# A change to a kernel

A Trainium2 kernel in raw Bass. Each change is traced through the code before it is run; then its result is given, and at the end why.

## The inputs

From the reference program:

~~~python
kernel_name = 'mk_macaron_d1_jaxref_r4_fe6fb5'
~~~

The reference program's inputs, by name, type and shape:

~~~text
L0_attn_u: float32 [2, 1024, 512]
L0_attn_W_in: float32 [2320, 512]
L0_attn_conv_w: float32 [1280, 1, 4]
L0_attn_conv_b: float32 [1280]
L0_attn_dt_bias: float32 [16]
L0_attn_A_log: float32 [16]
L0_attn_D: float32 [16]
L0_attn_norm_w: float32 [1024]
L0_attn_W_out: float32 [512, 1024]
L0_ffn_W_router: float32 [512, 8]
L0_ffn_We_gate: float32 [8, 512, 352]
L0_ffn_We_up: float32 [8, 512, 352]
L0_ffn_We_down: float32 [8, 352, 512]
L0_ffn_Ws_gate: float32 [512, 704]
L0_ffn_Ws_up: float32 [512, 704]
L0_ffn_Ws_down: float32 [704, 512]
~~~

## The kernel

This version passes the check below. Parts that the changes do not touch are left out, as marked.

~~~python
import concourse.bass as bass
from concourse import mybir
P = 128
D = 512
KD = D // P
TOK = 2048
NT = TOK // P
NB = 4
TB = NT // NB
BATCH = 2
BPB = NB // BATCH
TPB = NT // BATCH
NE = 8
FE = 352
NS = 2
# ... lines 16 to 21 left out
SJ = NS * NB // 2
# ... lines 23 to 29 left out
TILES = [(2 * BIG + t // 3, 1) if t % 3 == 2 else (2 * (t - t // 3), 2) for t in range(NTL)]
STEPS = [(j, a) for j, (_, count) in enumerate(TILES) for a in range(count)]
assert len(STEPS) == SLOTS and sorted(s + a for s, c in TILES for a in range(c)) == list(range(SLOTS))
# ... lines 33 to 43 left out
NF = len(FCH)
HEADS = 16
HD = 64
DI = HEADS * HD
KI = DI // P
NCH = 10
TAPS = 4
# ... lines 51 to 61 stand in the diff
class Chain:
    def __init__(self, eng, sem):
        self.eng, self.sem, self.count, self.turn = eng, sem, 0, 0
    def mark(self, ins):
        ins.then_inc(self.sem, 1)
        self.count += 1
    def join(self):
        self.eng.wait_ge(self.sem, self.turn + self.count)
    def step(self, ins):
        self.mark(ins)
        self.join()
    def enter(self, i, per_turn):
        self.turn, self.start, self.per_turn = i * per_turn, self.count, per_turn
    def leave(self, turns):
        assert self.count - self.start == self.per_turn, self.count - self.start
        self.count += (turns - 1) * self.per_turn
        self.turn = 0
# ... lines 79 to 84 stand in the diff
    def sb(name, shape, dt=F):
        return nc.alloc_sbuf_tensor(name, shape, dt)
    def sem(name):
        return nc.alloc_semaphore(name)
    def each(ap, n):
        return ap.rearrange("p (a o) -> p a o", o=1).broadcast_to([P, ap.shape[1], n])
    def some(ap, n):
        return ap.rearrange("p (o a) -> p o a", o=1).broadcast_to([P, n, ap.shape[1]])
    X = sb("X", [P, NT, D])
    ident = sb("ident", [P, P])
# ... lines 95 to 113 left out
    r_sum = sb("r_sum", [P, NT, NE], B16)
# ... lines 115 to 122 left out
    stri_b = sb("stri_b", [P, P], B16)
    cw = sb("cw", [P, NCH, TAPS + 1])
    hp = sb("hp", [P, 3 * HEADS])
    nw = sb("nw", [P, KI])
    negA = sb("negA", [P, HEADS])
    tri = sb("tri", [P, P])
# ... lines 129 to 135 stand in the diff
        def place(name, shape, dt=F):
            size = {F: 4, R: 4, U32: 4, B16: 2, F16: 2}[dt]
            for n in shape[1:]:
# ... lines 139 to 147 left out
    d_lo[0] = ff("d_lo0", [P, NF, D], R)
# ... lines 149 to 153 left out
    d_hi = ff("d_hi", [P, 2, NF, D], R)
    for m in range(1, RING):
        d_lo[m] = ff(f"d_lo{m}", [P, NF, D], R)
# ... lines 157 to 160 left out
    gate = ff("gate", [P, 2, D])
    hT = ff("hT", [P, 2, NF, D], R)
    xn = ff("xn", [P, NT, D])
    xs0 = ff("xs0", [P, 2, KD, D], R)
    xs1 = ff("xs1", [P, 2, KD, D], R)
    xs = [xs0, xs1]
    xn_at, xs0_at, xs1_at = (t[:].tensor.manual_sbuf_range[0] for t in (xn, xs0, xs1))
# ... lines 168 to 177 left out
    assert r_out[:].tensor.manual_sbuf_range[1] <= r_idx[:].tensor.manual_sbuf_range[0]
    assert r_in[:].tensor.manual_sbuf_range[1] <= r_cmp[:].tensor.manual_sbuf_range[0]
    oh_lo = nc.alloc_sbuf_tensor_at("oh_lo", [P, OHB, OHN, P], F16, offset=r_a[:].tensor.manual_sbuf_range[0])
    oh_hi = nc.alloc_sbuf_tensor_at("oh_hi", [P, OHB, OHN, SLOTS], F16, offset=oh_lo[:].tensor.manual_sbuf_range[1])
    assert oh_hi[:].tensor.manual_sbuf_range[1] <= 229376
    XG = 6
    xg = nc.alloc_sbuf_tensor_at("xg", [P, XG, D], F, offset=xn_at)
    yg = nc.alloc_sbuf_tensor_at("yg", [P, 2, TOPK, D], F, offset=xn_at + 8 * D * 2)
    ys = nc.alloc_sbuf_tensor_at("ys", [P, 2, 2, D], F, offset=xs0_at)
    xgT = nc.alloc_sbuf_tensor_at("xgT", [P, 2, 2, KD, P], R, offset=xs0_at + 8 * D * 2)
    mx = placer(arena)
    NQ = TB * HEADS
    zs = mx("zs", [P, TB, DI])
    wo = mx("wo", [P, 2, KI, D], R)
    xc = mx("xc", [P, NCH, D])
    y = mx("y", [P, 2, DI])
    L = mx("L", [P, HEADS, P])
    GB = mx("GB", [P, 2 * P])
    Bt = GB[:, P:2 * P]
    xdt = mx("xdt", [P, DI])
    xw = mx("xw", [P, DI])
    xD = mx("xD", [P, DI])
    dtT = xD[0:HEADS, 0:D]
    ysq = mx("ysq", [P, DI], B16)
    d_x = mx("d_x", [P, NQ])
    d_e = mx("d_e", [P, NQ])
    d_z = mx("d_z", [P, NQ])
    d_q = mx("d_q", [P, NQ])
    d_p = mx("d_p", [P, NQ])
    dts = mx("dts", [P, NQ])
    d_a = mx("d_a", [P, NQ])
    ncs = mx("ncs", [P, NQ])
    w_raw = mx("w_raw", [P, 2, KD, WU])
    S = mx("S", [P, 2, DI])
    acc = mx("acc", [P, 2, D])
    xn_m = acc
    yT = mx("yT", [P, 2, KI, P], R)
    wdt_raw = mx("wdt_raw", [P, KD, HEADS])
    wdt = mx("wdt", [P, 2, KD, HEADS], R)
    halo = mx("halo", [P, NCH, TAPS - 1])
    ssq = mx("ssq", [P, 2])
    rs = mx("rs", [P, 2])
    aparts = mx("aparts", [P, 3, NQ], B16)
# ... lines 221 to 226 stand in the diff
    pre = mx_x("pre", [P, 2, TAPS - 1 + D])
    place_of = lambda t: t[:].tensor.manual_sbuf_range
# ... lines 229 to 235 stand in the diff
    s_x = [sem(f"s_x{b}") for b in range(NB)]
    s_const = sem("s_const")
# ... lines 238 to 244 left out
    s_bf = sem("s_bf")
# ... lines 246 to 307 left out
    m_raw = [sem(f"m_raw{q}") for q in range(2)]
    m_whi = sem("m_whi")
    m_wlo = sem("m_wlo")
    m_cp = sem("m_cp")
    m_pre = sem("m_pre")
# ... lines 313 to 317 left out
    m_dx = sem("m_dx")
    m_de = sem("m_de")
    m_ap = sem("m_ap")
    m_cs = sem("m_cs")
    m_ncs = sem("m_ncs")
# ... lines 323 to 329 stand in the diff
    m_Bt = sem("m_Bt")
    m_xdt = sem("m_xdt")
    m_xD = sem("m_xD")
    m_xw = sem("m_xw")
    m_C = sem("m_C")
    m_yc = sem("m_yc")
    m_yd = sem("m_yd")
    m_M = sem("m_M")
    m_D = sem("m_D")
    m_Sd = sem("m_Sd")
    m_S = sem("m_S")
    m_E = sem("m_E")
    m_yi = sem("m_yi")
    m_yg = sem("m_yg")
    m_sq = sem("m_sq")
    m_rs = sem("m_rs")
    m_F = sem("m_F")
    m_yhi = sem("m_yhi")
    m_ylo = sem("m_ylo")
    m_out = sem("m_out")
    m_res = sem("m_res")
# ... lines 351 to 361 left out
    def wait_residual(eng, k):
# ... lines 363 to 366 left out
        elif k:
            eng.wait_ge(m_res, nm * NT)
    def loop_waits(eng, i):
        def after(s, n, each_turn, unit=1):
            if n <= 0:
                return
            eng.wait_ge(s, (i * each_turn + n) * unit)
        def settle(*sems):
            for s, each_turn in sems:
                eng.wait_ge(s, i * each_turn + each_turn)
        return after, settle
    block = nc.Block()
    with block:
        @block.sync
        def _(sp):
            def load_x(b):
                sp.dma_start(X[:, b * TB:(b + 1) * TB, :], x[:, b * TB:(b + 1) * TB, :]).then_inc(s_x[b], 16)
            load_x(0)
            for dst, src in ((wr, w_router), (cw, conv), (hp, heads), (nw, norm_w)):
                sp.dma_start(dst[:], src).then_inc(s_const, 16)
            def ffn(k):
                nf, nm = phase_counts(k)
                def load_piece(piece, e, s):
                    ds = bass.ds(e, 1)
                    to, arrived = raw_at[piece][s % RING][:], f_raw[piece][s % RING]
                    if piece == 0:
                        sp.dma_start(to, w_gate[ds].rearrange("o p c n -> p (o c) n")).then_inc(arrived, 16)
                    elif piece == 1:
                        sp.dma_start(to, w_up[ds].rearrange("o p c n -> p (o c) n")).then_inc(arrived, 16)
# ... lines 396 to 400 left out
                def used(piece, s):
                    if s < NS:
                        if piece < 2:
                            sp.wait_ge(f_gu, (nf * JOBS + (s + 1) * SJ // NS) * NF)
                        else:
                            sp.wait_ge(f_dn, (nf * 2 * SJ + (s + 1) * SJ // NS) * TB)
                    else:
                        sp.wait_ge((e_g, e_u, t_dn)[piece], nf * SLOTS + LAST[s - NS] + 1)
                def load(piece, s):
# ... lines 410 to 415 left out
                    else:
                        first, count = TILES[s - NS]
                        at = first + count - 1
                        load_piece(piece, sp.value_load(slot_e[0:1, at:at + 1], min_val=0, max_val=NE - 1), s)
                for piece in range(3):
                    if k and piece < 2:
                        sp.wait_ge(m_yg, nm * NT - 2 + piece)
                    elif k:
                        wait_residual(sp, k)
# ... lines 425 to 432 left out
                for b in range(NB):
                    sp.wait_ge(n_xn, nf * NT + (b + 1) * TB)
                    sp.dma_start(token_x[b * TB * P:(b + 1) * TB * P, :].rearrange("(a p) n -> p a n", p=P),
                                 xn[:, b * TB:(b + 1) * TB]).then_inc(d_xn, 16)
                sp.wait_ge(n_slot, 2 * (nf + 1))
# ... lines 438 to 440 left out
            def mixer(k):
                nf, _ = phase_counts(k)
                sp.wait_ge(t_dn, nf * SLOTS)
                sp.wait_ge(t_tp, nf * SLOTS)
                sp.wait_ge(b_tp, nf * 2 * TB)
                sp.dma_start(zs[:], w_out.rearrange("a p k n -> p a (k n)")).then_inc(m_wo_raw, 16)
# ... lines 447 to 461 stand in the diff
            shared, routed = nf * 2 * SJ * TB, nf * TOPK * NT
            def store(first, tiles):
                sp.dma_start(out[:, first:first + tiles, :], X[:, first:first + tiles, :]).then_inc(s_out, 16)
            sp.wait_ge(f_acc, shared - SJ * TB)
            for b in range(2):
                sp.wait_ge(g_add, routed - TOPK * (NT - (b + 1) * TB))
                store(b * TB, TB)
            sp.wait_ge(g_add, routed)
            sp.wait_ge(f_acc, shared - TB)
            store((2 + SECOND[2]) * TB, TB)
            for a in range(TB):
                sp.wait_ge(f_acc, shared - TB + a + 1)
                store((2 + SECOND[3]) * TB + a, 1)
            sp.wait_ge(s_out, (3 + TB) * 16)
        @block.gpsimd
        def _(pool):
            own = Chain(pool, c_pool)
            slot_rows = lambda c: bass.IndirectOffsetOnAxis(ap=slots[:, c:c + 1], axis=0)
# ... lines 480 to 489 left out
            own.mark(pool.memset(ident[:], 0.0))
            own.mark(pool.memset(tri[:], 1.0))
# ... lines 492 to 501 left out
            def ffn(k):
# ... lines 503 to 510 left out
                for b in range(NB):
                    if b or not nm:
                        pool.wait_ge(n_var, nf * NB + b + 1 - nm)
# ... lines 514 to 526 left out
                pool.wait_ge(d_xn, (nf + 1) * NB * 16)
# ... lines 528 to 546 left out
            def mixer(k):
# ... lines 548 to 552 left out
                pool.tensor_tensor(w_hl[:, 0, 1], w_raw[:, 0], w_hl[:, 0, 0].bitcast(F), ALU.subtract).then_inc(m_wlo, 1)
                for piece in range(2):
                    pool.wait_ge(m_wo_hi, piece + 1)
                    pool.tensor_tensor(wo[:, 1, 2 * piece:2 * piece + 2], zs[:, piece].rearrange("p (k n) -> p k n", k=2),
                                       wo[:, 0, 2 * piece:2 * piece + 2].bitcast(F), ALU.subtract).then_inc(m_wo_lo0, 1)
                pool.wait_ge(g_add, nf * TOPK * NT)
                def turn(i):
                    after, settle = loop_waits(pool, i)
                    pool.tensor_tensor(S[:, 0], zero[:].broadcast_to([P, DI]), zero[:].broadcast_to([P, DI]), ALU.add)\
                        .then_inc(m_zero, 1)
                    def unit_lo(w):
                        after(m_whi, w + 1, BPB * NWU)
                        pool.tensor_tensor(w_hl[:, w % 2, 1], w_raw[:, w % 2], w_hl[:, w % 2, 0].bitcast(F),
                                           ALU.subtract).then_inc(m_wlo, 1)
                    def rms(n):
# ... lines 568 to 571 left out
                        pool.tensor_tensor(rs[:, it], rs[:, it], mhalf[:, 0:1], ALU.pow).then_inc(m_rs, 1)
                    for j in range(BPB):
# ... lines 574 to 578 left out
                        for q in range(TB):
# ... lines 580 to 592 left out
                            pool.tensor_tensor(xw[:].rearrange("p (h d) -> p h d", d=HD),
                                               xdt[:].rearrange("p (h d) -> p h d", d=HD),
                                               each(wd[:, hq], HD), ALU.mult).then_inc(m_xw, 1)
# ... lines 596 to 599 left out
                            pool.tensor_tensor(y[:, n % 2], y[:, n % 2], xD[:], ALU.add).then_inc(m_yd, 1)
                            after(m_yi, n + 1, TPB)
                            after(m_z, 8 * (j + 1), 8 * BPB)
                            pool.tensor_tensor(y[:, n % 2], y[:, n % 2], zs[:, q], ALU.mult).then_inc(m_yg, 1)
# ... lines 604 to 612 left out
        def _(act):
# ... lines 614 to 616 left out
            def split_hi(dst, src, signal):
                act.activation(dst, src, ACT.Copy).then_inc(signal, 1)
            def norm_w_out(chunks):
                act.wait_ge(m_wo_raw, 16)
                for c in chunks:
                    w = zs[:, c // 2, c % 2 * D:(c % 2 + 1) * D]
                    act.activation(w, w, ACT.Copy, scale=nw[:, c:c + 1]).then_inc(m_wo_n, 1)
# ... lines 624 to 626 left out
            def ffn(k):
# ... lines 628 to 639 left out
                def x_copy(t):
# ... lines 641 to 644 left out
                    act.activation(tmpT[t % 2][:], bank[5 + t % 3][:], ACT.Copy).then_inc(n_cp, 1)
# ... lines 646 to 672 left out
                def result(n):
                    j, a = STEPS[n]
                    first, count = TILES[j]
# ... lines 676 to 679 left out
                    act.activation(ys[:, q, a], bank[Y + n % 2][:], ACT.Copy).then_inc(t_y, 1)
# ... lines 681 to 689 left out
                for job in range(SJ):
# ... lines 691 to 702 left out
                    if job == 0:
                        act.wait_ge(n_sh, nf + 1)
                        act.activation(r_b[:], r_a[:], ACT.Exp).then_inc(n_ex, 1)
# ... lines 706 to 740 left out
            def mixer(k):
# ... lines 742 to 744 left out
                act.wait_ge(m_raw[0], 16)
# ... lines 746 to 748 left out
                def turn(i):
                    after, settle = loop_waits(act, i)
# ... lines 751 to 759 left out
                    def conv_in(n, c):
# ... lines 761 to 765 left out
                        act.activation(acc[:, c % 2], b[:], ACT.Identity, bias=cw[:, c, TAPS:TAPS + 1],
                                       scale=cw[:, c, TAPS - 1:TAPS]).then_inc(m_pre, 1)
# ... lines 768 to 770 left out
                    def y_hi(n):
                        for half in range(2):
                            after(m_F, 2 * n + half + 1, 2 * TPB)
                            after(m_out, n, TPB)
                            split_hi(yT[:, 0, 4 * half:4 * half + 4],
                                     bank[6 + half][:].rearrange("p (c t) -> p c t", c=4), m_yhi)
                    def squares(n):
                        after(m_yg, n + 1, TPB)
                        after(m_rs, n - 1, TPB)
                        after(m_sq, n, TPB)
                        act.activation(ysq[:], y[:, n % 2], ACT.Square, accum_out=ssq[:, n % 2:n % 2 + 1]).then_inc(m_sq, 1)
                    for j in range(BPB):
                        for u in range(NWU):
                            w = j * NWU + u
                            unit_hi(w + 1)
                            if u < 5:
                                for c in (2 * u, 2 * u + 1):
                                    n = j * NCH + c
                                    conv_in(n, c)
                                    if c == 1:
                                        after(m_D, j * TB, TPB)
# ... lines 792 to 796 left out
                                if u == 1:
                                    after(m_dtT, j + 1, BPB)
                                    after(m_yd, j * TB, TPB)
                                    act.activation(dtT, bank[3][0:HEADS, :], ACT.Copy).then_inc(m_dtc, 1)
# ... lines 801 to 818 stand in the diff
                        act.activation(ecs[:], cs, ACT.Exp)
                        act.activation(dec[:], tot, ACT.Exp)
                        act.activation(wd[:], d_p[:], ACT.Exp).then_inc(m_dec, 1)
# ... lines 822 to 838 stand in the diff
                                squares(n - 1)
                            act.wait_ge(l_tp, i * TPB + (n + TB + 1))
                            split_hi(xb[:, 0, :, q * P:(q + 1) * P], bank[3][:].rearrange("p (c t) -> p c t", c=KD), l_hi)
# ... lines 842 to 848 stand in the diff
                with act.Fori(0, BATCH) as i:
                    turn(i)
            for k, what in enumerate(PLAN):
                (ffn if what == "ffn" else mixer)(k)
        @block.vector
        def _(dve):
            own = Chain(dve, c_dve)
# ... lines 856 to 865 left out
            def ln_scale(dst, xt, s):
                return dve.tensor_scalar(dst, xt, mv[:, s, 0:1], rstd[:, s:s + 1], ALU.subtract, ALU.mult)
            def lo_half(hl_lo, value, hl_hi, signal):
                dve.tensor_tensor(hl_lo, value, hl_hi.bitcast(F), ALU.subtract).then_inc(signal, 1)
            def ffn(k):
# ... lines 871 to 878 left out
                def block_scale(b):
                    if b or not nm:
                        dve.wait_ge(n_rstd, nf * NB + b + 1 - nm)
# ... lines 882 to 890 left out
                def shift_logits():
# ... lines 892 to 894 left out
                    dve.tensor_tensor(r_a[:], logits, each(r_1[:], NE), ALU.subtract).then_inc(n_sh, 1)
                def choose():
# ... lines 897 to 912 left out
                    dve.tensor_tensor(r_sum[:], r_msk[:, 0:NT], r_msk[:, NT:2 * NT], ALU.add).then_inc(n_msk, 1)
# ... lines 914 to 971 left out
                def one_hots(group):
                    buf = group % OHB
                    if group >= OHB:
                        dve.wait_ge(n_place_g, nf * (GROUPS - 1) + group - OHB + 1)
# ... lines 976 to 1009 left out
                def add_routed(t):
                    dve.wait_ge(g_y[t % 2], (nf * NT // 2 + t // 2 + 1) * TOPK * 16)
                    for slot in range(TOPK):
                        residual_written()
                        dve.scalar_tensor_tensor(X[:, t, :], yg[:, t % 2, slot], r_val[:, slot, t:t + 1], X[:, t, :],
                                                 ALU.mult, ALU.add).then_inc(g_add, 1)
# ... lines 1016 to 1091 left out
                for job in range(SJ):
                    v = (SJ + job) * NF + 1
                    to_mixer = job == SJ - 1 and PLAN[k + 1:k + 2] == ("mixer",)
                    for c in range(NF):
# ... lines 1096 to 1108 left out
                        first = (job * NF + c - 2) * 2
# ... lines 1110 to 1116 left out
            def mixer(k):
                nf, nm = phase_counts(k)
                wait_residual(dve, k)
                def turn(i):
                    after, settle = loop_waits(dve, i)
# ... lines 1122 to 1129 left out
                    def residual(n):
# ... lines 1131 to 1133 left out
                        dve.scalar_tensor_tensor(xt, bank[2][:], rs[:, n % 2:n % 2 + 1], xt,
                                                 ALU.mult, ALU.add).then_inc(m_res, 1)
                    for j in range(BPB):
# ... lines 1137 to 1150 left out
                        def softplus():
                            three = lambda t: t[:].rearrange("p (q h) -> p q h", h=HEADS)
                            after(m_dtp, j + 1, BPB)
                            own.step(dve.tensor_tensor(three(d_x), bank[2][:, 0:NQ].rearrange("p (q h) -> p q h", h=HEADS),
                                                       some(hp[:, 0:HEADS], TB), ALU.add))
                            own.step(dve.tensor_scalar(d_q[:], d_x[:], -1.0, None, ALU.mult))
                            dve.tensor_tensor(d_z[:], d_x[:], d_q[:], ALU.min).then_inc(m_dx, 1)
                        def log1p():
                            three = lambda t: t[:].rearrange("p (q h) -> p q h", h=HEADS)
                            after(m_de, j + 1, BPB)
                            own.step(dve.tensor_scalar(d_q[:], d_e[:], 2.0, None, ALU.add))
                            own.step(dve.reciprocal(d_p[:], d_q[:]))
                            own.step(dve.tensor_tensor(d_z[:], d_e[:], d_p[:], ALU.mult))
                            own.step(dve.tensor_tensor(d_q[:], d_z[:], d_z[:], ALU.mult))
                            own.step(dve.tensor_scalar(d_p[:], d_q[:], LOG1P[-1], None, ALU.mult))
                            for c in reversed(LOG1P[:-1]):
                                own.step(dve.scalar_tensor_tensor(d_p[:], d_p[:], c, d_q[:], ALU.add, ALU.mult))
                            own.step(dve.scalar_tensor_tensor(d_p[:], d_p[:], 1.0, d_z[:], ALU.add, ALU.mult))
                            own.step(dve.tensor_scalar(d_x[:], d_x[:], 0.0, None, ALU.max))
                            own.step(dve.scalar_tensor_tensor(dts[:], d_p[:], 2.0, d_x[:], ALU.mult, ALU.add))
                            own.step(dve.tensor_tensor(three(d_a), three(dts), some(negA[:], TB), ALU.mult))
                            own.step(dve.tensor_scalar(d_a[:], d_a[:], -1.0, DECAY_FLOOR, ALU.mult, ALU.max))
                            own.step(dve.tensor_copy(aparts[:, 0], d_a[:]))
                            own.step(dve.tensor_tensor(d_q[:], d_a[:], aparts[:, 0], ALU.subtract))
                            own.step(dve.tensor_copy(aparts[:, 1], d_q[:]))
                            own.step(dve.tensor_tensor(d_a[:], d_q[:], aparts[:, 1], ALU.subtract))
                            dve.tensor_copy(aparts[:, 2], d_a[:]).then_inc(m_ap, 1)
                        for c in range(NCH):
# ... lines 1179 to 1181 left out
                            if j and c == 3:
                                residual(j * TB - 1)
                            if c == NCH - 3:
                                softplus()
                        log1p()
                        after(m_cs, j + 1, BPB)
                        own.step(dve.tensor_scalar(ncs[:], bank[2][:, NQ:2 * NQ], -1.0, None, ALU.mult))
                        dve.tensor_tensor(d_p[:], bank[2][:, 2 * NQ:3 * NQ], ncs[:], ALU.add).then_inc(m_ncs, 1)
                        for q in range(TB):
                            n = j * TB + q
                            hq = slice(q * HEADS, (q + 1) * HEADS)
                            HB = HEADS // 2
                            nxt = i * TPB + (n + TB)
                            if j == BPB - 1:
# ... lines 1196 to 1207 stand in the diff
                                if half == 0:
                                    own.mark(ins)
                            ins.then_inc(m_xdt, 1)
                            if q >= 1:
                                y_lo(n - 1)
                            after(m_yd, n, TPB)
                            for half in range(2):
                                hs = slice(half * DI // 2, (half + 1) * DI // 2)
                                ins = dve.tensor_tensor(heads_of(xD[:, hs]), heads_of(bank[4 + half][:]),
                                                        each(hp[:, 2 * HEADS + half * HB:2 * HEADS + (half + 1) * HB], HD),
                                                        ALU.mult)
                                if half == 0:
                                    own.mark(ins)
                            ins.then_inc(m_xD, 1)
# ... lines 1222 to 1232 stand in the diff
                            after(m_dec, j + 1, BPB)
                            after(m_F, 2 * (n - 1), 2 * TPB)
                            after(m_sq, n - 1, TPB)
                            for half in range(2):
                                hs = slice(half * DI // 2, (half + 1) * DI // 2)
                                ins = dve.tensor_tensor(heads_of(y[:, n % 2, hs]), heads_of(bank[6 + half][:]),
                                                        each(ecs[:, q * HEADS + half * HB:q * HEADS + (half + 1) * HB], HD),
# ... lines 1240 to 1246 left out
                            after(m_D, n + 1, TPB)
                            after(m_Sd, n + 1, TPB)
# ... lines 1249 to 1255 stand in the diff
                            dve.tensor_tensor(y[:, n % 2, DI // 2:DI], y[:, n % 2, DI // 2:DI], bank[7][:], ALU.add)\
# ... lines 1257 to 1263 stand in the diff
                    lo_half(wo[:, 1, 2 * piece:2 * piece + 2], zs[:, piece].rearrange("p (k n) -> p k n", k=2),
                            wo[:, 0, 2 * piece:2 * piece + 2], m_wo_lo1)
                dve.wait_ge(m_wdt_hi, 1)
                lo_half(wdt[:, 1], wdt_raw[:], wdt[:, 0], m_wdt_lo)
                own_steps = 2 * TB + NCH * (TAPS - 2) + 2 + 21 + 1 + TB * 5
                with dve.Fori(0, BATCH) as i:
                    own.enter(i, BPB * own_steps + NCH * (2 * BPB - 1))
                    turn(i)
                own.leave(BATCH)
            dve.wait_ge(s_ready, READY)
# ... lines 1274 to 1281 stand in the diff
        def _(pe):
            pe.wait_ge(s_ready, READY)
            pe.wait_ge(s_bf, 1)
            pe.wait_ge(s_const, 64)
            pe.matmul(bank[0][:, 0:P], ones_b[:], tri_b[:], start=True, stop=True)
            pe.matmul(bank[0][:, P:P + NT], tri_b[:], ones_b[:, 0:NT], start=True, stop=True).then_inc(s_iota, 1)
            def ffn(k):
# ... lines 1289 to 1291 left out
                def transpose(bk, src, signal):
                    for c in range(KD):
                        ins = pe.transpose(bank[bk][:, c * P:(c + 1) * P], src[:, c * P:(c + 1) * P], ident[:])
# ... lines 1295 to 1352 left out
                def row(n, bk):
                    pe.wait_ge(t_xg[n % XG], (nf * len(range(n % XG, SLOTS, XG)) + n // XG + 1) * 16)
                    transpose(bk, xg[:, n % XG], t_tp)
                def place(part):
                    for group in GROUPS_AT[part // 2] if part % 2 else ():
                        if group == 0:
                            pe.wait_ge(f_acc, n_acc + PLACE_JOB * TB)
                        pe.wait_ge(n_oh, nf * GROUPS + group + 1)
# ... lines 1361 to 1363 left out
                        ins.then_inc(n_place if group == GROUPS - 1 else n_place_g, 1)
# ... lines 1365 to 1490 left out
            def mixer(k):
                def turn(i):
                    after, settle = loop_waits(pe, i)
                    def y_features(n):
                        after(m_yg, n + 1, TPB)
                        for half in range(2):
                            for c in range(4):
                                ins = pe.transpose(bank[6 + half][:, c * P:(c + 1) * P],
                                                   y[:, n % 2, (4 * half + c) * P:(4 * half + c + 1) * P], ident[:])
                            ins.then_inc(m_F, 1)
                    def project(n):
# ... lines 1502 to 1505 left out
                        after(m_res, n, TPB)
                        m = 0
                        for half in range(2):
                            after(m_ylo, 2 * n + half + 1, 2 * TPB)
                            for c in range(4 * half, 4 * half + 4):
                                for hy, hw in HALVES:
                                    ins = pe.matmul(bank[2][:], yT[:, hy, c], wo[:, hw, c],
# ... lines 1513 to 1518 stand in the diff
                            w = j * NWU + u
                            after(m_wlo, w + 1, BPB * NWU)
                            wt = w_hl[:, w % 2]
                            if u < 5:
# ... lines 1523 to 1529 stand in the diff
                                    m = 0
                                    for kc in range(KD):
# ... lines 1532 to 1540 left out
                                if u == 1:
                                    pe.wait_ge(m_wdt_lo, 1)
                                    for m, (kc, (hw, hx)) in enumerate([(c, h) for c in range(KD) for h in HALVES]):
                                        ins = pe.matmul(bank[3][0:HEADS, :], wdt[:, hw, kc], xb[:, hx, kc],
                                                        start=(m == 0), stop=(m == 3 * KD - 1))
                                    ins.then_inc(m_dtT, 1)
                                if u == 2:
                                    after(m_dtc, j + 1, BPB)
                                    after(m_res, j * TB, TPB)
                                    for q in range(TB):
                                        ins = pe.matmul(bank[2][:, q * HEADS:(q + 1) * HEADS], dtT[:, q * P:(q + 1) * P],
# ... lines 1552 to 1557 stand in the diff
                                        wait_residual(pe, k)
                                        after(m_ylo, 2 * j * TB, 2 * TPB)
                                        after(m_yi, j * TB, TPB)
                                    else:
                                        after(m_z, n - 1, 8 * BPB)
                                    for q in (2 * half, 2 * half + 1):
                                        m = 0
                                        for kc in range(KD):
                                            for hx, hw in HALVES:
                                                ins = pe.matmul(bank[6 + half][:, (q % 2) * WU:(q % 2 + 1) * WU],
                                                                xb[:, hx, kc, q * P:(q + 1) * P], wt[:, hw, kc],
# ... lines 1569 to 1600 stand in the diff
                            after(m_dtc, j + 1, BPB)
                            pe.wait_ge(l_lo, i * TPB + (n + TB))
                            pe.matmul(bank[3][:, 0:P], xc[:, 0, tt], xc[:, 1, tt], start=True, stop=True)
                            pe.transpose(bank[3][:, P:2 * P], xc[:, 0, tt], ident[:]).then_inc(m_G, 1)
                            after(m_S, n, TPB)
                            for half in range(2):
                                for c in range(4):
# ... lines 1608 to 1618 stand in the diff
                            after(m_ylo, 2 * n, 2 * TPB)
                            if q == 0:
                                after(m_z, 8 * (j + 1), 8 * BPB)
                            for half in range(2):
                                ins = pe.matmul(bank[6 + half][:], xc[:, 1, tt], S[:, n % 2, half * 512:(half + 1) * 512],
                                                start=True, stop=True)
# ... lines 1625 to 1630 stand in the diff
                            ins.then_inc(l_tp, 1)
                            after(m_xw, n + 1, TPB)
                            after(m_xD, n + 1, TPB)
                            for half in range(2):
                                ins = pe.matmul(bank[4 + half][:], Bt, xw[:, half * 512:(half + 1) * 512],
                                                start=True, stop=True)
                            ins.then_inc(m_D, 1)
                            after(m_yc, n + 1, TPB)
                            for g in range(HG):
                                after(m_M, HG * n + g + 1, HG * TPB)
# ... lines 1641 to 1650 stand in the diff
            for k, what in enumerate(PLAN):
                (ffn if what == "ffn" else mixer)(k)
def arrange(inputs):
# ... lines 1654 to 1658 left out
    def experts(routed, shared):
        half = shared.shape[1] // NS
        return np.concatenate([routed, shared.reshape(D, NS, half).transpose(1, 0, 2)])
    x = a["L0_attn_u"].reshape(NT, P, D).transpose(1, 0, 2)
    w_in = a["L0_attn_W_in"].T
    units = np.concatenate([w_in[:, 2 * DI:2 * DI + 2 * P], w_in[:, DI:2 * DI], w_in[:, :DI]], axis=1)
    units = by_rows(units.reshape(D, NWU, WU).transpose(1, 0, 2))
    taps = np.concatenate([a["L0_attn_conv_w"].reshape(-1, TAPS), a["L0_attn_conv_b"][:, None]], axis=1)
    taps = np.concatenate([taps[DI:], taps[:DI]]).reshape(NCH, P, TAPS + 1).transpose(1, 0, 2)
    heads = np.concatenate([a["L0_attn_dt_bias"], a["L0_attn_A_log"], a["L0_attn_D"]])
    w_out = by_rows(a["L0_attn_W_out"].T)
    return {
# ... lines 1671 to 1674 left out
        "w_down": np.concatenate([a["L0_ffn_We_down"], a["L0_ffn_Ws_down"].reshape(NS, FE, D)]),
        "w_in": units,
        "w_dt": by_rows(w_in[:, 2 * DI + 2 * P:]),
        "conv": taps,
        "heads": np.broadcast_to(heads, (P, heads.size)),
# ... lines 1680 to 1696 left out
~~~

## The check

Each version is built for the chip and then run in the instruction-level simulator with its race detector on. The run must end, and the outputs must be finite and agree with the reference within bounds. A version can fail by a data race, a semaphore race, a deadlock, NaN or inf, wrong values, a read of memory that it has not written, or a refusal by the build. The simulator fills memory that was never written with NaN and refuses most reads of bytes that still belong to an earlier tile.

## Change 1, to the kernel above

~~~diff
--- before.py
+++ after.py
@@ -51,11 +51,11 @@
 WU = 256
 NWU = 9
 HG = 4
+CS_UNIT = 7
 GH = HEADS // HG
 EPS = 1e-5
 ROUTE = 0.5
 DECAY_FLOOR = -120.0
-MASKED = -30000.0
 HALVES = [(0, 0), (0, 1), (1, 0)]
 LOG1P = [1.0 / (2 * k + 1) for k in range(1, 9)]
 PLAN = ("ffn", "mixer", "ffn")
@@ -79,6 +79,7 @@
 def program(nc, x, w_router, w_gate, w_up, w_down, w_in, w_dt, conv, heads, norm_w, w_out, out):
     token_x = nc.dram_tensor("token_x", (TOK, D), mybir.dt.float32, kind="Internal").ap()
     routed_y = nc.dram_tensor("routed_y", (SLOTS * P, D), mybir.dt.float32, kind="Internal").ap()
+    cs_rows = nc.dram_tensor("cs_rows", (TB * HEADS, P), mybir.dt.float32, kind="Internal").ap()
     F, R, B16, U32 = mybir.dt.float32, mybir.dt.float32r, mybir.dt.bfloat16, mybir.dt.uint32
     F16 = mybir.dt.float16
     ACT, ALU, AX = mybir.ActivationFunctionType, mybir.AluOpType, mybir.AxisListType
@@ -129,7 +130,6 @@
     tri_b = sb("tri_b", [P, P], B16)
     ones_b = sb("ones_b", [P, P], B16)
     ident_b = sb("ident_b", [P, P], B16)
-    mask_b = sb("mask_b", [P, P], B16)
     arena = nc.sbuf_base
     def placer(start):
         at = [(start + 63) // 64 * 64]
@@ -221,6 +221,7 @@
     ecs = mx("ecs", [P, NQ])
     dec = mx("dec", [P, NQ])
     wd = mx("wd", [P, NQ])
+    csT = mx("csT", [P, P])
     xb = xs0
     mx_x = placer(xs1_at)
     w_hl = mx_x("w_hl", [P, 2, 2, KD, WU], R)
@@ -229,7 +230,7 @@
     assert place_of(zs)[1] <= place_of(d_lo[0])[1] and place_of(wo)[1] <= place_of(u_hi)[1]
     assert place_of(w_raw)[0] == place_of(xg)[0] and place_of(w_raw)[1] <= place_of(yg)[0]
     assert place_of(acc)[0] >= place_of(yg)[1] and place_of(xgT)[1] <= xs1_at
-    assert place_of(wdt_raw)[0] >= xn_at + 3 * TB * D * 4 and place_of(wd)[1] <= xs0_at
+    assert place_of(wdt_raw)[0] >= xn_at + 3 * TB * D * 4 and place_of(csT)[1] <= xs0_at
     assert place_of(g_lo[0])[1] <= place_of(zs)[0] + 2 * DI * 4 and place_of(u_lo[0])[1] <= place_of(zs)[0] + 3 * DI * 4
     assert place_of(w_hl) == place_of(xs1)
     bank = [nc.alloc_psum_tensor(f"bank{i}", [P, 512], F) for i in range(8)]
@@ -323,7 +324,10 @@
     m_dec = sem("m_dec")
     m_zp = sem("m_zp")
     m_z = sem("m_z")
-    m_B = sem("m_B")
+    m_csT = sem("m_csT")
+    m_rows = sem("m_rows")
+    m_Lraw = [sem(f"m_Lraw{g}") for g in range(HG)]
+    m_Gm = sem("m_Gm")
     m_L = sem("m_L")
     m_G = sem("m_G")
     m_xt = sem("m_xt")
@@ -447,15 +451,28 @@
                 for j in range(2):
                     sp.dma_start(w_raw[:, j], w_in[j]).then_inc(m_raw[j], 16)
                 sp.dma_start(wdt_raw[:], w_dt).then_inc(m_wdt, 16)
-                with sp.Fori(0, BPB * NWU - 1) as i:
-                    for q in range(2):
-                        w = i * 2 + 2 + q
-                        sp.wait_ge(m_wlo, w - 1)
-                        u = sp.snap(w % NWU)
-                        sp.dma_start(w_raw[:, q], w_in[bass.ds(u, 1), :, :, :].rearrange("o p c n -> p (o c) n"))\
-                            .then_inc(m_raw[q], 16)
-                sp.wait_ge(m_wlo, BATCH * BPB * NWU - 1)
-                sp.dma_start(w_raw[:, 0], w_in[0]).then_inc(m_raw[0], 16)
+                def unit(w):
+                    sp.wait_ge(m_wlo, w - 1)
+                    sp.dma_start(w_raw[:, w % 2], w_in[w % NWU]).then_inc(m_raw[w % 2], 16)
+                def decay_rows(n):
+                    for g in range(HG):
+                        if n:
+                            sp.wait_ge(m_E, HG * (n - 1) + g + 1)
+                        first = n % TB * HEADS + g * GH
+                        row = cs_rows[first:first + GH, :].rearrange("(o r) n -> o (r n)", o=1)
+                        sp.dma_start(L[:, g * GH:(g + 1) * GH].rearrange("p h t -> p (h t)"),
+                                     row.broadcast_to([P, GH * P])).then_inc(m_Lraw[g], 16)
+                for b in range(NB):
+                    for u in range(NWU):
+                        if u == NWU - 1:
+                            sp.wait_ge(m_csT, b + 1)
+                            sp.dma_start(cs_rows, csT[0:NQ, :]).then_inc(m_rows, 16)
+                        w = b * NWU + u + 2
+                        if w <= NB * NWU:
+                            unit(w)
+                    sp.wait_ge(m_rows, (b + 1) * 16)
+                    for q in range(TB):
+                        decay_rows(b * TB + q)
             for k, what in enumerate(PLAN):
                 (ffn if what == "ffn" else mixer)(k)
             nf, _ = phase_counts(len(PLAN))
@@ -801,18 +818,21 @@
                             else:
                                 if u == 5:
                                     conv_out(j * NCH + NCH - 1, NCH - 1)
+                                    after(m_dx, j + 1, BPB)
+                                    act.activation(d_e[:], d_z[:], ACT.Exp).then_inc(m_de, 1)
                                     act.wait_ge(m_wo_lo0, 2)
                                     act.wait_ge(m_wo_lo1, 2)
                                     after(m_yg, j * TB, TPB)
+                                if u == CS_UNIT:
+                                    after(m_cs, j + 1, BPB)
+                                    after(m_ncs, j + 1, BPB)
+                                    act.activation(csT[0:NQ, :], bank[2][0:NQ, 3 * NQ:3 * NQ + P], ACT.Copy).then_inc(m_csT, 1)
                                 for half in range(2):
                                     n = j * 8 + (u - 5) * 2 + half
                                     after(m_zp, n + 1, 8 * BPB)
                                     act.activation(zs[:, 2 * half:2 * half + 2, (u - 5) * WU:(u - 4) * WU],
                                                    bank[6 + half][:].rearrange("p (q n) -> p q n", q=2),
                                                    ACT.Silu).then_inc(m_z, 1)
-                                if u == 6:
-                                    after(m_dx, j + 1, BPB)
-                                    act.activation(d_e[:], d_z[:], ACT.Exp).then_inc(m_de, 1)
                         after(m_cs, j + 1, BPB)
                         after(m_ncs, j + 1, BPB)
                         cs, tot = bank[2][:, NQ:2 * NQ], bank[2][:, 2 * NQ:3 * NQ]
@@ -822,17 +842,15 @@
                         for q in range(TB):
                             n = j * TB + q
                             for g in range(HG):
-                                after(m_B, HG * n + g + 1, HG * TPB)
-                                after(m_E, n, TPB)
+                                after(m_Lraw[g], n + 1, TPB, unit=16)
                                 for h in range(g * GH, (g + 1) * GH):
-                                    ins = act.activation(L[:, h], bank[g % 2][:, (h % GH) * P:(h % GH + 1) * P], ACT.Exp,
+                                    ins = act.activation(L[:, h], L[:, h], ACT.Exp,
                                                          bias=ncs[:, q * HEADS + h:q * HEADS + h + 1])
                                 ins.then_inc(m_L, 1)
                                 if g == 0:
-                                    after(m_G, n + 1, TPB)
+                                    after(m_Gm, n + 1, TPB)
                                     after(m_D, n, TPB)
-                                    after(m_M, HG * n, HG * TPB)
-                                    act.activation(GB[:], bank[3][:, 0:2 * P], ACT.Copy).then_inc(m_Bt, 1)
+                                    act.activation(Bt, bank[3][:, P:2 * P], ACT.Copy).then_inc(m_Bt, 1)
                                 if g == 1 and q >= 1:
                                     y_hi(n - 1)
                             if q >= 1:
@@ -842,7 +860,7 @@
                     y_hi(TPB - 1)
                     squares(TPB - 1)
                     settle((m_zp, 8 * BPB), (m_conv, BPB * NCH), (m_xc, BPB * NCH),
-                           (m_yg, TPB), (m_D, TPB), (m_E, TPB), (m_M, HG * TPB), (m_rs, TPB), (m_sq, TPB),
+                           (m_yg, TPB), (m_D, TPB), (m_E, HG * TPB), (m_M, HG * TPB), (m_rs, TPB), (m_sq, TPB),
                            (m_out, TPB), (m_yd, TPB))
                 act.wait_ge(m_wdt, 16)
                 split_hi(wdt[:, 0], wdt_raw[:], m_wdt_hi)
@@ -1196,12 +1214,14 @@
                                 nxt = dve.snap(nxt % NT)
                             x_next = X[:, bass.ds(nxt, 1), :].rearrange("p o n -> p (o n)")
                             ln_stats([x_next], [q], l_var)
+                            after(m_G, n + 1, TPB)
+                            dve.tensor_tensor(GB[:, 0:P], bank[3][:, 0:P], tri[:], ALU.mult).then_inc(m_Gm, 1)
                             for half in range(2):
                                 hs = slice(half * DI // 2, (half + 1) * DI // 2)
                                 after(m_xt, 2 * n + half + 1, 2 * TPB)
                                 if half == 0:
                                     after(m_xw, n, TPB)
-                                    after(m_E, n, TPB)
+                                    after(m_E, HG * n, HG * TPB)
                                 ins = dve.tensor_tensor(heads_of(xdt[:, hs]), heads_of(bank[4 + half][:]),
                                                         each(dts[:, q * HEADS + half * HB:q * HEADS + (half + 1) * HB], HD),
                                                         ALU.mult)
@@ -1222,11 +1242,11 @@
                             dve.wait_ge(l_rstd, i * TPB + (n + TB + 1))
                             dve.wait_ge(l_tp, i * TPB + (n + TB - 1))
                             ln_scale(xn_m[:, q % 2], x_next, q).then_inc(l_xn, 1)
-                            after(m_Bt, n + 1, TPB)
+                            after(m_Gm, n + 1, TPB)
                             for g in range(HG):
                                 after(m_L, HG * n + g + 1, HG * TPB)
-                                dve.tensor_tensor(L[:, g * GH:(g + 1) * GH], L[:, g * GH:(g + 1) * GH],
-                                                  some(GB[:, 0:P], GH), ALU.mult).then_inc(m_M, 1)
+                                dve.scalar_tensor_tensor(L[:, g * GH:(g + 1) * GH], L[:, g * GH:(g + 1) * GH], 1.0,
+                                                         some(GB[:, 0:P], GH), ALU.min, ALU.mult).then_inc(m_M, 1)
                             if q >= 1:
                                 residual(n - 1)
                             after(m_C, n + 1, TPB)
@@ -1249,7 +1269,7 @@
                             new = S[:, (n + 1) % 2]
                             own.mark(dve.tensor_tensor(new[:, 0:DI // 2], new[:, 0:DI // 2], bank[4][:], ALU.add))
                             dve.tensor_tensor(new[:, DI // 2:DI], new[:, DI // 2:DI], bank[5][:], ALU.add).then_inc(m_S, 1)
-                            after(m_E, n + 1, TPB)
+                            after(m_E, HG * (n + 1), HG * TPB)
                             after(m_yd, n + 1, TPB)
                             own.mark(dve.tensor_tensor(y[:, n % 2, 0:DI // 2], y[:, n % 2, 0:DI // 2], bank[6][:],
                                                        ALU.add))
@@ -1257,7 +1277,7 @@
                                 .then_inc(m_yi, 1)
                     y_lo(TPB - 1)
                     residual(TPB - 1)
-                    settle((m_xw, TPB), (m_yd, TPB), (m_E, TPB), (m_F, 2 * TPB), (m_sq, TPB), (m_out, TPB),
+                    settle((m_xw, TPB), (m_yd, TPB), (m_E, HG * TPB), (m_F, 2 * TPB), (m_sq, TPB), (m_out, TPB),
                            (m_yg, TPB), (l_tp, TPB))
                 for piece in range(2, 4):
                     dve.wait_ge(m_wo_hi, piece + 1)
@@ -1274,8 +1294,7 @@
             own.mark(dve.tensor_copy(tri_b[:], tri[:]))
             own.mark(dve.tensor_copy(ident_b[:], ident[:]))
             own.mark(dve.memset(ones_b[:], 1.0))
-            own.mark(dve.tensor_tensor(stri_b[:], tri[:], ident[:], ALU.subtract))
-            dve.tensor_scalar(mask_b[:], tri[:], 1.0, -MASKED, ALU.subtract, ALU.mult).then_inc(s_bf, 1)
+            dve.tensor_tensor(stri_b[:], tri[:], ident[:], ALU.subtract).then_inc(s_bf, 1)
             for k, what in enumerate(PLAN):
                 (ffn if what == "ffn" else mixer)(k)
         @block.tensor
@@ -1513,6 +1532,16 @@
                                                     start=(m == 0), stop=(m == 3 * KI - 1))
                                     m += 1
                         ins.then_inc(m_out, 1)
+                    def decays(j):
+                        after(m_ap, j + 1, BPB)
+                        for dst, mat in ((1, tri_b), (2, ones_b)):
+                            for p in range(3):
+                                pe.matmul(bank[2][:, dst * NQ:(dst + 1) * NQ], mat[:], aparts[:, p],
+                                          start=(p == 0), stop=(p == 2))
+                        for p in range(3):
+                            ins = pe.matmul(bank[2][0:NQ, 3 * NQ:3 * NQ + P], aparts[:, p], tri_b[:],
+                                            start=(p == 0), stop=(p == 2))
+                        ins.then_inc(m_cs, 1)
                     for j in range(BPB):
                         pe.wait_ge(l_lo, i * TPB + (j + 1) * TB)
                         for u in range(NWU):
@@ -1523,7 +1552,6 @@
                                 for c in (2 * u, 2 * u + 1):
                                     n = j * NCH + c
                                     if c < 2:
-                                        after(m_L, HG * j * TB, HG * TPB)
                                         after(m_pre, j * NCH, BPB * NCH)
                                     else:
                                         after(m_pre, n - 1, BPB * NCH)
@@ -1552,6 +1580,8 @@
                                                         ident[0:HEADS, 0:HEADS], start=True, stop=True)
                                     ins.then_inc(m_dtp, 1)
                             else:
+                                if u == CS_UNIT:
+                                    decays(j)
                                 for half in range(2):
                                     n = j * 8 + (u - 5) * 2 + half
                                     if u == 5:
@@ -1569,32 +1599,9 @@
                                                                 start=(m == 0), stop=(m == 3 * KD - 1))
                                                 m += 1
                                     ins.then_inc(m_zp, 1)
-                        after(m_ap, j + 1, BPB)
-                        for dst, mat in ((1, tri_b), (2, ones_b)):
-                            for p in range(3):
-                                ins = pe.matmul(bank[2][:, dst * NQ:(dst + 1) * NQ], mat[:], aparts[:, p],
-                                                start=(p == 0), stop=(p == 2))
-                        ins.then_inc(m_cs, 1)
-                        def decays(n, q, g):
-                            if q == 0 and g < 2:
-                                after(m_pre, (j + 1) * NCH, BPB * NCH)
-                            else:
-                                after(m_L, HG * n + g - 1, HG * TPB)
-                            dst = bank[g % 2]
-                            pe.matmul(dst[:].rearrange("p (h t) -> p h t", h=GH), ident_b[:], some(mask_b[:], GH),
-                                      start=True, stop=False)
-                            for h in range(GH):
-                                col = q * HEADS + g * GH + h
-                                for p in range(3):
-                                    ins = pe.matmul(dst[:, h * P:(h + 1) * P],
-                                                    aparts[:, p, col:col + 1].broadcast_to([P, P]), tri_b[:],
-                                                    start=False, stop=(h == GH - 1 and p == 2))
-                            ins.then_inc(m_B, 1)
                         for q in range(TB):
                             n = j * TB + q
                             tt = slice(q * P, (q + 1) * P)
-                            decays(n, q, 0)
-                            decays(n, q, 1)
                             if q == 0:
                                 after(m_xc, (j + 1) * NCH, BPB * NCH)
                             after(m_Bt, n, TPB)
@@ -1608,11 +1615,8 @@
                                     ins = pe.transpose(bank[4 + half][:, c * P:(c + 1) * P],
                                                        xc[:, 2 + 4 * half + c, tt], ident[:])
                                 ins.then_inc(m_xt, 1)
-                            decays(n, q, 2)
                             if q >= 1:
                                 y_features(n - 1)
-                            decays(n, q, 3)
-                            if q >= 1:
                                 project(n - 1)
                             pe.wait_ge(m_zero, i + 1)
                             after(m_yi, n, TPB)
@@ -1625,6 +1629,7 @@
                             ins.then_inc(m_C, 1)
                             pe.wait_ge(l_xn, i * TPB + (n + TB + 1))
                             after(m_Bt, n + 1, TPB)
+                            after(m_Gm, n + 1, TPB)
                             for c in range(KD):
                                 ins = pe.transpose(bank[3][:, c * P:(c + 1) * P], xn_m[:, q % 2, c * P:(c + 1) * P],
                                                    ident[:])
@@ -1641,10 +1646,10 @@
                                 for h in range(g * GH, (g + 1) * GH):
                                     ins = pe.matmul(bank[6 + h // 8][:, (h % 8) * HD:(h % 8 + 1) * HD], L[:, h],
                                                     xdt[:, h * HD:(h + 1) * HD], start=True, stop=True)
-                            ins.then_inc(m_E, 1)
+                                ins.then_inc(m_E, 1)
                     y_features(TPB - 1)
                     project(TPB - 1)
-                    settle((m_S, TPB), (m_L, HG * TPB), (m_pre, BPB * NCH), (m_res, TPB), (m_ylo, 2 * TPB),
+                    settle((m_S, TPB), (m_pre, BPB * NCH), (m_res, TPB), (m_ylo, 2 * TPB),
                            (m_yi, TPB), (m_Bt, TPB), (m_z, 8 * BPB), (m_dec, BPB), (l_lo, TPB))
                 with pe.Fori(0, BATCH) as i:
                     turn(i)
~~~

### Trace

1. Hunks in order:
- `CS_UNIT = 7` is added and `MASKED` and `mask_b` go. A DRAM tensor `cs_rows` [64,128] and an SBUF tile `csT` [128,128] are added.
- `m_B` is replaced by `m_csT`, `m_rows`, `m_Lraw[g]` and `m_Gm`.
- SP: `Fori` is unrolled into `unit(w)`, a `csT` store and `decay_rows(n)`.
- ACT: the `d_e` exp moves to u=5, the `csT` copy is added at u=7, exp on `L` runs in place, and `Bt` waits on `m_Gm`.
- DVE: masked `GB[:, 0:P]`, `min` then `mult` on `L`, `m_E` counted by HG.
- DVE setup: `stri_b` now raises `s_bf`.
- PE: `decays(j)` into bank 2 at u=7; the decay matmuls in banks 0 and 1 are removed; `m_E` is raised per group.

2. Does `csT` fit? `w_raw` starts at `xn_at`, by the assert. From there: `w_raw` 8192, `S` 8192, `acc` 4096, `yT` 8192, making 28672. Then `wdt_raw` 256, `wdt` 512, `halo` 120 padded to 128, `ssq` 64, `rs` 64, `aparts` 384, and `ecs`, `dec`, `wd` 768, making 30848. `csT` adds 512, giving 31360. `xn` holds 16*512*4 = 32768 bytes and `xs0` is placed after it, so 1408 bytes remain and the assert holds.

3. Algebra. `aparts[:, p]` is [128,64] and `tri_b` is [128,128], so the output is [64,128] with row q*16+h holding the running sum over t. It sits in columns 192..319 of bank 2, inside 512. The three groups run one after another, and each ends before the next `start=True` clears bits, so no open partial sum is lost. `decay_rows` reads rows `n % TB * HEADS + g * GH` to +3, which matches `col` in the removed code. `L[s,h,t]` becomes exp(cs_t - cs_s), the old orientation.

4. Mask. For s<=t the exponent is at most about 0, so `min` with 1.0 leaves it alone except for rounding. For s>t the exponent is positive, `min` gives 1, and `tri` makes `GB[s,t]` zero. Can exp reach inf? The sum over 127 steps passes 88.7 if the mean decay passes about 0.7, and `DECAY_FLOOR` permits 120 per step. Then `L` briefly holds inf, but `min` runs before `mult`, so inf*0 is never formed and everything later is finite. Only a check on intermediates would object; the input distribution is left out. This remains a residual risk.

5. Bank 2. PE waits `m_ap`, which follows DVE's `softplus` read. DVE reads it after `m_cs`; ACT's copy waits both `m_cs` and `m_ncs`, so DVE has finished reading. ACT's later `ecs` read is the same engine, and `m_dec` follows it. The following `project` in bank 2 needs y data that passed `after(m_dec...)` on DVE. No two engines meet in the bank.

6. Bank 3. PE raises `m_G`; DVE reads 0:P and raises `m_Gm`; ACT waits `m_Gm` before reading P:2P; PE waits `m_Bt` and `m_Gm` before the `xn_m` transposes. That is a chain with no overlap. `GB[:, 0:P]` is rewritten at n+1 after DVE's own `after(m_E, HG * (n + 1), ...)` at the end of n, which implies `m_M` of all four groups. DVE's read waits `m_Gm`, covering the same-engine read after write.

7. `L`. First trip: `decay_rows(0)` has no `m_E` wait, and `L` overlays ffn storage. SP has waited `m_csT` >= 1, which stands behind ACT's first block, PE's and DVE's `wait_residual`, and the shared and routed work, so old users are finished. Middle trip: n=5, g=2 waits `m_E` >= 4*4+2+1 = 19, tile 4 group 2. That increment follows `m_M` and `m_L` of that group. Last: n=15, g=3 waits 60 of 64. ACT waits `(i*8+n+1)*16` on `m_Lraw[g]`. Each semaphore has one DMA in flight, since the next waits on a result of the former.

8. `cs_rows` and `csT` reuse. The store for b=1 waits `m_csT` >= 2. ACT raises it after waiting all `m_Lraw` of block 0, so every DRAM read has landed. The same waits imply `m_rows` >= 16, so the old store has read `csT`. Reads wait `m_rows` >= (b+1)*16, the full completion count that the Trainium skill's DMA page demands for dependent DMAs.

9. SP deadlock? Block 0: u=0..7 issue units 2..9, waiting `m_wlo` 1..8. At u=8 SP waits `m_csT` >= 1. This needs PE's unit 7 stage, `m_ap`, `m_de` and `m_dx`; unit 7 was issued at u=5, unit 8 at u=6 and unit 9 at u=7. Unit 10 then needs `m_wlo` >= 9, the low half of unit 8, whose inputs are loaded. While `decay_rows` holds SP, PE is in its q loop and needs no later unit. Last: b=3, u=7 gives w=36, with `m_wlo` >= 35 and `w_in[0]` into slot 0, as the removed tail did; u=8 gives 37 and is skipped.

10. Cross-engine order at u=5..7. ACT waits `m_dx` after `conv_out(9)`; `softplus` runs at c=7, earlier on DVE. PE waits `m_ap` at u=7, DVE waits `m_de` raised at u=5, and ACT waits `m_ncs` at u=7 before that unit's `m_zp`, while PE issues `decays` before those matmuls. No cycle forms.

11. The q loop. DVE waits `m_G` n+1 before `m_xt`, in PE's order. ACT's `Bt` now waits DVE at tile n; DVE finishes n-1 with `m_E` HG*n, whose `L` exps ACT issued at n-1. `y_hi(n-1)` sits after `Bt`, and DVE's `y_lo(n-1)` and `residual(n-1)` in tile n, which depend on it, come after `m_Gm`. It progresses.

12. Removed waits. PE's `m_L` wait at c<2 protected banks 0 and 1 from ACT's decay reads; those reads are gone, and `m_pre` covers conv. ACT's `m_M` wait protected `GB[:, 0:P]`, which ACT no longer writes. `own_steps` is unchanged since the new DVE op is not in `own`. `aparts` is rewritten after DVE's `m_cs` wait. `settle` totals use HG*TPB for `m_E`. Pool lines that might wait `m_E` are left out.

13. Operands. The `csT` copy reads PSUM partitions 0..63 and writes fp32 SBUF there. The broadcast is on a DMA source, which may repeat. `scalar_tensor_tensor` takes an immediate and two SBUF inputs, both starting at partition 0. All are legal.

14. Weighing: no ordering or space fault appears. The riskiest new access is the DMA into `L` beside its in-place users, closed by `sp.wait_ge(m_E, HG * (n - 1) + g + 1)`. The residual doubt is a transient inf before `ALU.min`. The forecast is a pass.

Verdict before the run: it passes the check (chance of passing: 73 in 100).

### Result

The version produced NaN or inf.

~~~text
NonfiniteError: dt.float32@L_95_set+1920:[[2048, 128], [1, 128]]_acted has 7 nonfinite elements, 0.042724609375%
~~~

## Why change 1 failed

Another version passed the same check. Against the failing version:

~~~diff
--- before.py
+++ after.py
@@ -206,7 +206,7 @@
     d_p = mx("d_p", [P, NQ])
     dts = mx("dts", [P, NQ])
     d_a = mx("d_a", [P, NQ])
-    ncs = mx("ncs", [P, NQ])
+    cs_k = mx("cs_k", [P, NQ])
     w_raw = mx("w_raw", [P, 2, KD, WU])
     S = mx("S", [P, 2, DI])
     acc = mx("acc", [P, 2, D])
@@ -844,9 +844,11 @@
                             for g in range(HG):
                                 after(m_Lraw[g], n + 1, TPB, unit=16)
                                 for h in range(g * GH, (g + 1) * GH):
-                                    ins = act.activation(L[:, h], L[:, h], ACT.Exp,
-                                                         bias=ncs[:, q * HEADS + h:q * HEADS + h + 1])
-                                ins.then_inc(m_L, 1)
+                                    ins = act.activation(L[:, h], L[:, h], ACT.Relu, scale=-1.0,
+                                                         bias=cs_k[:, q * HEADS + h:q * HEADS + h + 1])
+                                own.step(ins)
+                                group = L[:, g * GH:(g + 1) * GH]
+                                act.activation(group, group, ACT.Exp, scale=-1.0).then_inc(m_L, 1)
                                 if g == 0:
                                     after(m_Gm, n + 1, TPB)
                                     after(m_D, n, TPB)
@@ -865,7 +867,9 @@
                 act.wait_ge(m_wdt, 16)
                 split_hi(wdt[:, 0], wdt_raw[:], m_wdt_hi)
                 with act.Fori(0, BATCH) as i:
+                    own.enter(i, TPB * HG)
                     turn(i)
+                own.leave(BATCH)
             for k, what in enumerate(PLAN):
                 (ffn if what == "ffn" else mixer)(k)
         @block.vector
@@ -1203,8 +1207,8 @@
                                 softplus()
                         log1p()
                         after(m_cs, j + 1, BPB)
-                        own.step(dve.tensor_scalar(ncs[:], bank[2][:, NQ:2 * NQ], -1.0, None, ALU.mult))
-                        dve.tensor_tensor(d_p[:], bank[2][:, 2 * NQ:3 * NQ], ncs[:], ALU.add).then_inc(m_ncs, 1)
+                        own.step(dve.tensor_copy(cs_k[:], bank[2][:, NQ:2 * NQ]))
+                        dve.tensor_tensor(d_p[:], bank[2][:, 2 * NQ:3 * NQ], cs_k[:], ALU.subtract).then_inc(m_ncs, 1)
                         for q in range(TB):
                             n = j * TB + q
                             hq = slice(q * HEADS, (q + 1) * HEADS)
@@ -1245,8 +1249,8 @@
                             after(m_Gm, n + 1, TPB)
                             for g in range(HG):
                                 after(m_L, HG * n + g + 1, HG * TPB)
-                                dve.scalar_tensor_tensor(L[:, g * GH:(g + 1) * GH], L[:, g * GH:(g + 1) * GH], 1.0,
-                                                         some(GB[:, 0:P], GH), ALU.min, ALU.mult).then_inc(m_M, 1)
+                                dve.tensor_tensor(L[:, g * GH:(g + 1) * GH], L[:, g * GH:(g + 1) * GH],
+                                                  some(GB[:, 0:P], GH), ALU.mult).then_inc(m_M, 1)
                             if q >= 1:
                                 residual(n - 1)
                             after(m_C, n + 1, TPB)
~~~

The message names `L`, which has 2048 elements per partition. Offset 1920 = 15*128 is head 15, and 7 of 128*128 elements is the printed 0.0427 %. The suffix `_acted` points to the in-place `act.activation(L[:, h], L[:, h], ACT.Exp, bias=ncs[...])`. It computes exp(cs_t - cs_s) for every pair. For s > t, where cs falls, the exponent is a positive sum of up to 127 decays. Past about 88.7, fp32 exp is inf. `ALU.min` and the zeros of `tri` act only afterwards, on DVE.

The passing kernel added `mask_b`, -30000 for s > t, in PSUM before the exp.

The repair clamps first: `ACT.Relu, scale=-1.0, bias=cs_k` gives max(0, cs_s - cs_t), and `ACT.Exp, scale=-1.0` then gives at most 1. Masked entries become 1 and `GB` zeroes them, so `min` can go. The overflow is cured, not hidden.

The rule comes from the check and the message: no inf may appear in an activation's result, even if discarded. On a chip, `min` would likely turn inf into 1 before the product, leaving right values (not run).

The trace in hindsight. Step 4 reached the cause and then set it aside. It computed that exp overflows once the mean decay passes about 0.7, noted that `DECAY_FLOOR` permits 120 per step, and wrote "Only a check on intermediates would object". The stated check lists "NaN or inf" as a failure of its own beside the finite outputs, and the message shows that it was applied to the activation's result in `L`. It leaned on the `min`-before-`mult` order, which protects only what comes after it. It left the inputs' range open, while the removed line `dve.tensor_scalar(mask_b[:], tri[:], 1.0, -MASKED, ...)` showed that the passing code held these exponents down before the exp. Step 12 lists removed waits but never this removed bound. Step 14 then ranked the overflow as a leftover doubt below a pass. The byte sum in step 2 and the semaphore counts in steps 7 and 9 hold on recount, and no second fault was named.

To carry over. When a change moves a causal mask from before an exp to after it, bound the exponent of the masked entries at the exp itself. A later `min` or zero factor does not satisfy a check that inspects the activation's own result.
